# A change to a kernel

A Trainium2 kernel in raw Bass. Each change is traced through the code before it is run; then its result is given, and at the end why.

## The kernel

This version passes the check below. Parts that the changes do not touch are left out, as marked.

~~~python
from contextlib import ExitStack
import concourse.bass as bass
from concourse import mybir
ALU = mybir.AluOpType
ACT = mybir.ActivationFunctionType
AX_X = mybir.AxisListType.X
F32 = mybir.dt.float32
F16 = mybir.dt.float16
BF16 = mybir.dt.bfloat16
I32 = mybir.dt.int32
U16 = mybir.dt.uint16
U32 = mybir.dt.uint32
P = 128
EPS = 1e-5
SLOPE = 0.2
TOP_K = 2
FFN_ROWS = 256
SLOTS = 3
RUN = 2 * SLOTS
GROUP = 8
BODY = 16
QUARTER = 4
# ... lines 23 to 26 left out
def gnn_moe_kernel(nc, x, src, dst, g_w1, g_b1, g_w2, g_b2, wa1, ba1, wa2, ba2,
                   w_gate, b_gate, f_w1, f_b1, f_w2, f_b2, out):
    N, D = x.shape
    (E,) = src.shape
    X, _, H = f_w1.shape
    KD, KH = D // P, H // P
    REAL = ceil_div(N, P)
    LAST = N - (REAL - 1) * P
    NB = ceil_div(REAL, 2) * 2
# ... lines 36 to 38 left out
    COLS = ceil_div(EC, GROUP) * GROUP
    def tiles_for(cols):
        return (cols * P + REAL * (P - 1)) // P
    WA = 304
    WB = COLS - WA
    WB_REAL = EC - WA
    TA = ceil_div(tiles_for(WA), BODY) * BODY
    TB = ceil_div(tiles_for(WB_REAL), BODY) * BODY
    TMAX = max(TA, TB)
# ... lines 48 to 50 left out
    PARTS = ((0, WA, TA), (WA, WB, TB))
# ... lines 52 to 54 left out
    ROW = D + 1
# ... lines 56 to 58 left out
    with ExitStack() as ctx:
        def sb(name, shape, dt=F32):
            return ctx.enter_context(nc.sbuf_tensor(name, shape, dt))
        def sem(name):
            return ctx.enter_context(nc.semaphore(name))
        banks = [ctx.enter_context(nc.psum_tensor(f"bank{i}", [P, 512], F32)) for i in range(8)]
        acc = sb("acc", [P, NB, D])
        ident = sb("ident", [P, P])
        ones = sb("ones", [P, P])
# ... lines 68 to 70 left out
        below = sb("below", [P, P])
        mean2 = sb("mean2", [P, NB])
        spread = sb("spread", [P, NB])
        rstd = sb("rstd", [P, NB])
        shift = sb("shift", [P, NB])
        row_f = sb("row_f", [P, TMAX])
        part = [dict(
            sender=sb(f"sender{n}", [P, t + BODY], I32), receiver=sb(f"receiver{n}", [P, t]),
            block=sb(f"block{n}", [P, t], I32)) for n, (_, _, t) in enumerate(PARTS)]
        a1row = sb("a1row", [P, NB, P])
        ring = sb("ring", [P, BODY, ROW])
# ... lines 82 to 87 left out
        def cut(shape, dt=F32, region=None):
            n = 1
            for m in shape:
                n *= m
            words = ceil_div(n * (2 if dt in (F16, BF16) else 4), 32) * 8
            if region is None:
                region, at = arena, used
            else:
                region, at = region
            a = region[:, at[0]:at[0] + words]
            at[0] += words
            a = (a if dt == F32 else a.bitcast(dt))[:, 0:n]
            if len(shape) == 2:
                a = a.rearrange("p (a b) -> p a b", a=shape[0])
            if len(shape) == 3:
                a = a.rearrange("p (a b c) -> p a b c", a=shape[0], b=shape[1])
            return a
# ... lines 105 to 116 left out
        sel = cut([NB, P], BF16)
        below16 = cut([P], BF16)
        mask = [cut([COLS], BF16) for _ in range(2)]
        a1flat = a1row[:, :, :].rearrange("p b m -> p (b m)")
        count_f, scan_f, ones_row = (a1flat[:, n * COLS:(n + 1) * COLS] for n in range(3))
        carry_i, digit_i = (a1flat[:, n * COLS:(n + 1) * COLS].bitcast(I32) for n in (3, 4))
        carry = [cut([COLS], BF16) for _ in range(3)]
        first_rows = cut([P], F16)
        after = cut([TMAX], F16)
        small = cut([16])
# ... lines 127 to 138 stand in the diff
        hot1 = [cut([P, GROUP], F16) for _ in range(2)]
        hot2 = [cut([P, GROUP], F16) for _ in range(2)]
        tile_hot = [cut([GROUP, TMAX], F16) for _ in range(2)]
        out_v1 = cut([TMAX])
        out_v2 = cut([TMAX], I32)
        out_hi = cut([TMAX], I32)
        used[0] = 0
        W1 = [cut([KD, H]) for _ in range(3)]
        W2 = [cut([KH, D]) for _ in range(3)]
        b2all = cut([X, D])
        hT = [cut([KH, FFN_ROWS]) for _ in range(2)]
        tiles = (a1flat, [0])
        xg = [cut([2, D], region=tiles) for _ in range(2)]
        xgT = [cut([KD, FFN_ROWS], region=tiles) for _ in range(2)]
        yo = [cut([2, D], region=tiles) for _ in range(2)]
        back = cut([4, 2, D], region=tiles)
        b1T = sb("b1T", [P, X * KH])
        b1raw = sb("b1raw", [X * KH, P])
        wg = sb("wg", [P, KD, X])
        bg = sb("bg", [P, X])
        yn = ring[:, :, :].rearrange("p a b -> p (a b)")[:, 0:8 * D].rearrange("p (a b) -> p a b", a=8)
# ... lines 160 to 173 left out
        et = sb("et", [P, 6, X])
        eti = sb("eti", [P, X], I32)
        posk_f = sb("posk_f", [P, NB])
        posk = sb("posk", [P, NB, TOP_K], I32)
        placesk = sb("placesk", [P, 4, TOP_K], I32)
        zeros = ring[:, :, :].rearrange("p a b -> p (a b)")[:, 0:4 * D]
        ecmp = sb("ecmp", [P, FT, X])
# ... lines 181 to 187 stand in the diff
                n[0] += 1
                ins.then_inc(s, 1)
                eng.wait_ge(s, n[0])
            return link
        def flat(ap):
            return ap.rearrange("p a b -> p (a b)")
# ... lines 194 to 197 left out
        s_x = [sem(f"x_loaded{n}") for n in range(5)]
        s_w = sem("weights_loaded")
        s_e = sem("edges_loaded")
        XG = [0, 12, 24, 36, REAL - 1]
        with nc.Block() as block:
            @block.vector
            def _(dve):
                nc.vector.memset(src_i[:, FULL:COLS], DEAD)
                nc.vector.memset(dst_i[:, FULL:COLS], 0)
                nc.vector.memset(acc[:, REAL - 1:NB, :], 0.0)
# ... lines 208 to 213 stand in the diff
                nc.vector.memset(unit[:, P:P + 1], 1.0).then_inc(s_const, 1)
            @block.sync
            def _(sp):
                sp.wait_ge(s_const, 2)
                for dram, tile in ((src, src_i), (dst, dst_i)):
                    sp.dma_start(tile[:, 0:FULL], dram[0:FULL * P].rearrange("(p j) -> p j", p=P)).then_inc(s_e, 16)
                    sp.dma_start(tile[0:TAIL, FULL:FULL + 1],
                                 dram[FULL * P:E].rearrange("(p j) -> p j", j=1)).then_inc(s_e, 16)
                for n in range(4):
                    a, b = XG[n], XG[n + 1]
                    sp.dma_start(acc[:, a:b, :], x[a * P:b * P, :].rearrange("(b p) d -> p b d", p=P)).then_inc(s_x[n], 16)
                sp.dma_start(acc[0:LAST, REAL - 1, :], x[(REAL - 1) * P:N, :]).then_inc(s_x[4], 16)
            @block.scalar
# ... lines 227 to 233 stand in the diff
                act.dma_start(bg[:, :], b_gate.partition_broadcast(P)).then_inc(s_w, 16)
                act.dma_start(b1raw[:, :], f_b1.rearrange("e (k p) -> (e k) p", p=P)).then_inc(s_w, 16)
            @block.gpsimd
            def _(pool):
                link = chain(pool, "pool_constants")
                for n, (_, _, t) in enumerate(PARTS):
                    nc.gpsimd.memset(part[n]["sender"][:, t:t + BODY], 0)
                nc.gpsimd.memset(sel, 1.0)
                nc.gpsimd.memset(first_rows, 1.0)
                nc.gpsimd.memset(below[:, :], 1.0)
                nc.gpsimd.memset(below16, 1.0)
                nc.gpsimd.memset(valid[:, :], 1.0)
                nc.gpsimd.memset(ident[:, :], 1.0)
                link(nc.gpsimd.iota(tmp_i, [[1, COLS]], base=0, channel_multiplier=0))
                nc.gpsimd.tensor_copy(iota_16[:, :], tmp_i[:, 0:TMAX])
                nc.gpsimd.tensor_copy(row_f[:, :], tmp_i[:, 0:TMAX])
                nc.gpsimd.tensor_copy(iota_m, tmp_i[:, 0:P].unsqueeze(2).to_broadcast([P, P, GROUP]))
                nc.gpsimd.tensor_copy(iota_1[:, :], tmp_i[:, 1:P + 1])
                nc.gpsimd.affine_select(out=sel, in_=sel, pattern=[[-1, NB], [0, P]], base=0, channel_multiplier=1,
                                        compare_op=ALU.is_equal, fill=0.0)
                nc.gpsimd.affine_select(out=first_rows, in_=first_rows, pattern=[[0, P]], base=REAL - 1,
                                        channel_multiplier=-1, compare_op=ALU.is_gt, fill=0.0)
                nc.gpsimd.affine_select(out=below[:, :], in_=below[:, :], pattern=[[1, P]], base=0,
                                        channel_multiplier=-1, compare_op=ALU.is_gt, fill=0.0)
                nc.gpsimd.affine_select(out=below16, in_=below16, pattern=[[1, P]], base=0,
# ... lines 259 to 261 left out
                link(nc.gpsimd.affine_select(out=ident[:, :], in_=ident[:, :], pattern=[[-1, P]], base=0,
                                             channel_multiplier=1, compare_op=ALU.is_equal, fill=0.0))
        s_mask = sem("mask_ready")
# ... lines 265 to 267 left out
        s_base = sem("bases_ready")
        s_cmp = sem("ends_compared")
        s_blk = sem("tile_blocks_ready")
        s_carry = sem("carries_ready")
        s_rank = sem("ranks_ready")
        s_ranked = sem("ranks_taken")
        s_bn = sem("moments_taken")
        s_var = sem("variance_ready")
        s_sd = sem("deviation_ready")
        s_xn = sem("xn_ready")
        s_acc = sem("xn_added")
# ... lines 279 to 294 stand in the diff
                nc.vector.bn_stats(flat(stats[:, bass.ds(b, 1), :]), flat(acc[:, bass.ds(b, 1), :])).then_inc(s_bn, 1)
            dve.wait_ge(s_bn, NB * (done + 1))
            nc.vector.tensor_tensor(mean2[:, :], stats[:, :, 1], stats[:, :, 4], ALU.add)
            nc.vector.tensor_tensor(rstd[:, :], stats[:, :, 2], stats[:, :, 5], ALU.add)
            link(nc.vector.tensor_tensor(spread[:, :], stats[:, :, 1], stats[:, :, 4], ALU.subtract))
            link(nc.vector.scalar_tensor_tensor(out=spread[:, :], in0=spread[:, :], scalar=0.25, in1=spread[:, :],
                                                op0=ALU.mult, op1=ALU.mult))
            link(nc.vector.scalar_tensor_tensor(out=rstd[:, :], in0=rstd[:, :], scalar=1.0 / D, in1=spread[:, :],
                                                op0=ALU.mult, op1=ALU.add))
# ... lines 304 to 311 stand in the diff
                pool.sem_inc(s_acc, 2)
                with pool.Fori(0, NB // 2) as b_2:
                    b = b_2 * 2
                    for u in range(2):
                        pool.wait_ge(s_xn, b + (u + 1))
                        a = acc[:, bass.ds(b + u, 1), :].rearrange("p b d -> p (b d)")
                        nc.gpsimd.tensor_tensor(a, a, xn[:, u, :], ALU.add).then_inc(s_acc, 1)
            @block.vector
            def _(dve):
                link = chain(dve, "dve_keys")
                shift_and = nc.vector.tensor_scalar
                dve.sem_inc(s_ranked, 2)
                dve.sem_inc(s_xij, 2)
                dve.wait_ge(s_e, 64)
                link(shift_and(tmp_i, src_i, 7, None, ALU.arith_shift_right))
                link(nc.vector.tensor_copy(block16, tmp_i))
                link(shift_and(tmp_i, dst_i, 3, None, ALU.arith_shift_right))
                link(nc.vector.tensor_scalar(v1_16, tmp_i, 1.0, None, ALU.add))
                link(shift_and(src_i, src_i, P - 1, None, ALU.bitwise_and))
                link(shift_and(dst_i, dst_i, 7, 7, ALU.bitwise_and, ALU.arith_shift_left))
# ... lines 332 to 342 stand in the diff
                for n, (c0, w, t) in enumerate(PARTS):
                    link(nc.vector.tensor_tensor_scan(out=scan_f[:, c0:c0 + w], data0=ones_row[:, 0:w],
                                                      data1=count_f[:, c0:c0 + w], initial=0.0,
                                                      op0=ALU.mult, op1=ALU.add))
                    link(nc.vector.tensor_scalar(small_i[:, n:n + 1], scan_f[:, c0 + w - 1:c0 + w], float(P - 1), None, ALU.add))
                    link(shift_and(small_i[:, n:n + 1], small_i[:, n:n + 1], 7, None, ALU.arith_shift_right))
                    link(nc.vector.tensor_copy(small[:, n:n + 1], small_i[:, n:n + 1]))
# ... lines 350 to 356 stand in the diff
                    link(nc.vector.tensor_scalar(carry_i[:, c0:c0 + w], scan_f[:, c0:c0 + w], small[:, 6 + n:7 + n],
                                                 None, ALU.add))
                for d in range(3):
                    link(shift_and(digit_i, carry_i, 127 << (7 * d), None, ALU.bitwise_and))
                    link(nc.vector.tensor_copy(carry[d], digit_i))
                nc.vector.memset(small[:, 14:15], 0.0).then_inc(s_carry, 1)
                for n, (c0, w, t) in enumerate(PARTS):
                    nc.vector.tensor_scalar(after[:, 0:t], row_f[:, 0:t], small[:, 4 + n:5 + n], None,
# ... lines 365 to 371 stand in the diff
                    dve.sem_inc(s_dve, 1)
                    for c, (a, z) in enumerate(RANK_CUTS):
                        last = nc.vector.copy_predicated(pos_f[:, a:z], mask[slot][:, a:z].bitcast(U16),
# ... lines 375 to 448 stand in the diff
                pe.sem_inc(s_xnT, 2)
                pe.sem_inc(s_a1b, 2)
                for c, (a, z) in enumerate(RANK_CUTS):
                    nc.tensor.matmul(banks[c][:, 0:z - a], unit[:, 0:P], iota_16[:, 0:z - a], start=True, stop=False)
                with pe.Fori(0, NB // 2) as b_2:
                    b = b_2 * 2
                    for u in range(2):
                        pe.wait_ge(s_mask, b + (u + 1))
                        pe.sem_inc(s_pe, 1)
                        for c, (a, z) in enumerate(RANK_CUTS):
                            mm = nc.tensor.matmul(banks[c][:, 0:z - a], unit[:, bass.ds(P - u - b, P)], mask[u][:, a:z],
                                                  start=False, stop=False)
                        mm.then_inc(s_counted, 1)
                for c, (a, z) in enumerate(RANK_CUTS):
# ... lines 463 to 509 stand in the diff
                sp.dma_start(xs.rearrange("(p a r) d -> p a (r d)", p=P, a=per),
                             zeros.unsqueeze(1).to_broadcast([P, per, 4 * D])).then_inc(s_xs0, 16)
                sp.sem_inc(s_dot, 2)
                with sp.Fori(0, NB // 2) as b_2:
                    b = b_2 * 2
                    for u in range(2):
                        sp.wait_ge(s_xij, b + (u + 3))
                        sp.dma_start(table[bass.ds((b + u) * P, P), :], xij[:, u, 0, :]).then_inc(s_tab[u], 16)
                    for u in range(2):
                        sp.wait_ge(s_tab[u], 8 * b + 16)
                        sp.sem_inc(s_dot, 1)
# ... lines 521 to 526 left out
        SORT_BANKS = ((0, 1), (2, 4))
        def one_hots(dve, n, g, slot):
            c0, w, t = PARTS[n]
            done = PARTS[0][1] // GROUP if n else 0
            at = g + (done + 1)
            cols = g * GROUP + (c0)
            dve.wait_ge(s_moved, at)
            def rep(a):
                return a[:, bass.ds(cols, GROUP)].unsqueeze(1).to_broadcast([P, P, GROUP])
            nc.vector.tensor_tensor(hot[slot], iota_m, rep(posl_16), ALU.is_equal).then_inc(s_lone, 1)
            for c in range(GROUP):
                nc.vector.tensor_scalar(tile_hot[slot][:, c, 0:t], iota_16[:, 0:t], post_f[:, bass.ds(cols + c, 1)], None,
                                        ALU.is_equal)
            dve.wait_ge(s_lone, at)
            nc.vector.tensor_tensor(hot1[slot], hot[slot], rep(v1_16), ALU.mult)
            nc.vector.tensor_tensor(hot2[slot], hot[slot], rep(v2_16), ALU.mult).then_inc(s_hot, 1)
        def move(pe, n, g, slot):
            done = PARTS[0][1] // GROUP if n else 0
            pe.wait_ge(s_hot, g + (done + 1))
            for c in range(GROUP):
                for v, h in enumerate((hot1, hot2)):
                    for k, (a, z) in enumerate(CUTS[n]):
                        mm = nc.tensor.matmul(banks[SORT_BANKS[n][v] + k][:, 0:z - a], h[slot][:, :, c],
                                              tile_hot[slot][:, c, a:z], start=False, stop=False)
            mm.then_inc(s_moved, 1)
        def open_or_close(n, first):
            for v in range(2):
                for k, (a, z) in enumerate(CUTS[n]):
                    mm = nc.tensor.matmul(banks[SORT_BANKS[n][v] + k][:, 0:z - a], unit[:, 0:P], iota_16[:, 0:z - a],
                                          start=first, stop=not first)
            mm.then_inc(s_opened if first else s_sorted, 1)
        def decode(dve, link, n):
            dve.wait_ge(s_sorted, n + 1)
            t = PARTS[n][2]
            for k, (a, z) in enumerate(CUTS[n]):
                link(nc.vector.tensor_copy(out_v1[:, a:z], banks[SORT_BANKS[n][0] + k][:, 0:z - a]))
                link(nc.vector.tensor_copy(out_v2[:, a:z], banks[SORT_BANKS[n][1] + k][:, 0:z - a]))
            link(nc.vector.tensor_scalar(out_hi[:, 0:t], out_v2[:, 0:t], 7, None, ALU.arith_shift_right))
            link(nc.vector.tensor_scalar(out_v2[:, 0:t], out_v2[:, 0:t], P - 1, None, ALU.bitwise_and))
            link(nc.vector.scalar_tensor_tensor(out=part[n]["receiver"][:, :], in0=out_v1[:, 0:t], scalar=1.0,
                                                in1=out_v2[:, 0:t], op0=ALU.min, op1=ALU.add))
            link(nc.vector.tensor_scalar(out_v1[:, 0:t], out_v1[:, 0:t], -1.0, 0.0, ALU.add, ALU.max))
            link(nc.vector.scalar_tensor_tensor(out=part[n]["sender"][:, 0:t], in0=out_v1[:, 0:t], scalar=8.0,
                                                in1=out_hi[:, 0:t], op0=ALU.mult, op1=ALU.add))
        with nc.Block() as block:
# ... lines 572 to 580 left out
            def _(pe):
                pe.sem_inc(s_moved, 2)
# ... lines 583 to 598 left out
        def gather(pool, n, i, done):
            for q in range(QUARTERS):
                pool.wait_ge(s_sum, i * BODY + (q * QUARTER + done + QUARTER))
                pool.wait_ge(s_place, i * QUARTERS + (q + done // QUARTER + 1 + QUARTERS * n))
                pool.sem_inc(s_dummy, 1)
# ... lines 604 to 607 left out
        def stage_places(n, q, t0):
            nc.scalar.copy(places[:, q, :], part[n]["sender"][:, bass.ds(t0, QUARTER)]).then_inc(s_place, 1)
        def gates(act, regs, n, i, done):
            for q in range(QUARTERS):
                t0 = i * BODY + q * QUARTER
                blocks = loaded(act, regs, n, t0)
                act.wait_ge(s_row[q], i * (16 * QUARTER) + (16 * QUARTER * (done // BODY + 1)))
                stage_places(n, q, t0 + BODY)
                for u in range(QUARTER):
                    act.wait_ge(s_lhs, t0 + (done + u + 1))
                    nc.scalar.activation(gate[:, u, :], flat(a1row[:, bass.ds(blocks[u], 1), :]), ACT.Sigmoid,
                                         bias=ring[:, q * QUARTER + u, D:ROW]).then_inc(s_gate, 1)
        def lhs_and_add(dve, regs, n, i, done, between):
            for q in range(QUARTERS):
                t0 = i * BODY + q * QUARTER
                blocks = loaded(dve, regs, n, t0)
                def make(u):
                    dve.wait_ge(s_gate, t0 + (done + u + 1))
                    dve.wait_ge(s_sum, t0 + (done + u + 13))
                    nc.vector.scalar_tensor_tensor(out=lhs[:, u, :], in0=iota_1[:, :],
                                                   scalar=part[n]["receiver"][:, bass.ds(t0 + u, 1)], in1=gate[:, u, :],
                                                   op0=ALU.is_equal, op1=ALU.mult).then_inc(s_lhs, 1)
                def add(u):
                    dve.wait_ge(s_sum, t0 + (done + u + 17))
                    dve.wait_ge(s_add, t0 + (done + u + 4))
                    a = flat(acc[:, bass.ds(blocks[u], 1), :])
                    nc.vector.tensor_tensor(a, a, sums[u][:, 0:D], ALU.add).then_inc(s_add, 1)
# ... lines 635 to 641 left out
        def tile_sums(pe, n, i, done, between):
            for q in range(QUARTERS):
                t0 = i * BODY + q * QUARTER
                for u in range(QUARTER):
                    pe.wait_ge(s_lhs, t0 + (done + u + 5))
                    pe.wait_ge(s_add, t0 + (done + u + 1))
# ... lines 648 to 652 left out
        with nc.Block() as block:
# ... lines 654 to 665 left out
            def _(dve):
                link = chain(dve, "dve_decode1")
                regs = [dve.alloc_register(f"dve_block{u}") for u in range(QUARTER)]
                dve.sem_inc(s_lhs, 4)
                dve.sem_inc(s_add, 4)
# ... lines 671 to 680 left out
            def _(pe):
                pe.sem_inc(s_sum, 16)
# ... lines 683 to 726 left out
        with nc.Block() as block:
            @block.vector
            def _(dve):
                link = chain(dve, "dve_route")
                dve.sem_inc(s_logit, 2)
                moments(dve, link, 1)
                with dve.Fori(0, NB // 2) as b_2:
                    b = b_2 * 2
                    for u in range(2):
                        dve.wait_ge(s_ynT, b + (u + 1))
                        normalized(u, bass.ds(b + u, 1)).then_inc(s_yn, 1)
# ... lines 738 to 754 left out
                nc.vector.tensor_tensor(diff[:, :], top[:, 0, :], top[:, 1, :], ALU.subtract).then_inc(s_diff, 1)
# ... lines 756 to 762 left out
                for e in range(X):
                    last = nc.vector.tensor_tensor_scan(out=esc[:, e, :], data0=ones[:, 0:NB], data1=ehs[:, e, :],
# ... lines 765 to 791 left out
            def _(act):
                act.sem_inc(s_ynTc, 2)
                act.wait_ge(s_b1, 1)
                nc.scalar.copy(b1T[:, :], banks[5][:, 0:X * KH]).then_inc(s_b1c, 1)
                act.wait_ge(s_var, 2)
                nc.scalar.activation(rstd[:, :], rstd[:, :], ACT.Sqrt).then_inc(s_sd, 1)
                with act.Fori(0, NB // 2) as b_2:
                    b = b_2 * 2
                    for u in range(2):
                        act.wait_ge(s_ynT, b + (u + 3))
                        nc.scalar.copy(ynT[:, u * KD:(u + 1) * KD, :],
                                       banks[u][:, 0:KD * P].rearrange("p (k m) -> p k m", k=KD)).then_inc(s_ynTc, 1)
                act.wait_ge(s_diff, 1)
                nc.scalar.activation(wk[0][:, :], diff[:, :], ACT.Sigmoid)
                nc.scalar.activation(wk[1][:, :], diff[:, :], ACT.Sigmoid, scale=-1.0).then_inc(s_wk, 1)
            @block.tensor
            def _(pe):
                pe.sem_inc(s_ynT, 2)
                nc.tensor.transpose(banks[5][:, 0:X * KH], b1raw[:, :], ident[0:X * KH, 0:X * KH]).then_inc(s_b1, 1)
                with pe.Fori(0, NB // 2) as b_2:
                    b = b_2 * 2
                    for u in range(2):
                        pe.wait_ge(s_yn, b + (u + 1))
                        pe.wait_ge(s_ynTc, b + (u + 1))
                        for k in range(KD):
                            mm = nc.tensor.transpose(banks[u][:, k * P:(k + 1) * P], yn[:, u, k * P:(k + 1) * P], ident[:, :])
                        mm.then_inc(s_ynT, 1)
                    for u in range(2):
                        pe.wait_ge(s_ynTc, b + (u + 3))
                        for k in range(KD):
                            mm = nc.tensor.matmul(banks[7][:, bass.ds((b + u) * X, X)], ynT[:, u * KD + k, :], wg[:, k, :],
                                                  start=(k == 0), stop=(k == KD - 1))
                        mm.then_inc(s_logit, 1)
                pe.wait_ge(s_etot, 1)
                nc.tensor.matmul(banks[6][:, 0:X], below[:, :], etot[:, :], start=True, stop=True)
                nc.tensor.matmul(banks[6][:, X:2 * X], ones[:, :], etot[:, :], start=True, stop=True).then_inc(s_eoff, 1)
# ... lines 828 to 830 left out
        with nc.Block() as block:
            @block.vector
            def _(dve):
                def stage(b, u):
                    dve.wait_ge(s_sfree, b + (u + 1))
                    nc.vector.tensor_copy(placesk[:, u, :], flat(posk[:, bass.ds(b + u, 1), :]))
                    normalized(u, bass.ds(b + u, 1)).then_inc(s_tok, 1)
# ... lines 838 to 845 left out
            def _(pool):
                def send(u, rows):
                    for k in range(TOP_K):
                        pool.indirect_dma_start(out=xs[:, :],
                                                out_offset=bass.IndirectOffsetOnAxis(ap=placesk[0:rows, u, k:k + 1], axis=0),
                                                in_=yn[0:rows, u, :], in_offset=None).then_inc(s_sent[u], 16)
                with pool.Fori(0, (REAL - 1) // 4) as b_4:
                    b = b_4 * 4
                    for u in range(4):
                        pool.wait_ge(s_tok, b + (u + 1))
                        pool.sem_inc(s_dummy, 1)
# ... lines 857 to 860 left out
            def _(sp):
                sp.sem_inc(s_sfree, 4)
                with sp.Fori(0, (REAL - 1) // 4) as b_4:
                    b = b_4 * 4
                    for u in range(4):
                        sp.wait_ge(s_sent[u], 8 * b + 16 * TOP_K)
                        sp.sem_inc(s_sfree, 1)
# ... lines 868 to 875 left out
        HB = 4
# ... lines 877 to 880 left out
        def each_tile(eng, step, first=0):
# ... lines 882 to 889 left out
        with nc.Block() as block:
            @block.sync
            def _(sp):
                sp.dma_start(flat(b2all), f_b2.rearrange("e d -> (e d)").partition_broadcast(P)).then_inc(s_b2, 16)
                def load(t, j):
                    rows, w = j % 2, j % SLOTS
# ... lines 896 to 905 left out
                    sp.dma_start(xg[rows], rows_of.rearrange("(s p) d -> p s d", p=P)).then_inc(s_xg[rows], 16)
                each_tile(sp, load)
            @block.tensor
            def _(pe):
                pe.sem_inc(s_mm2, SLOTS)
                def up(t, j):
                    u, w = j % 2, j % SLOTS
                    pe.wait_ge(s_xg[u], t * 8 + 16 * (j // 2 + 1))
                    for k in range(KD):
                        for s in range(2):
                            mm = nc.tensor.transpose(banks[0][:, k * FFN_ROWS + s * P:k * FFN_ROWS + (s + 1) * P],
                                                     xg[u][:, s, k * P:(k + 1) * P], ident[:, :])
                    mm.then_inc(s_xT, 1)
                    pe.wait_ge(s_wl[w], t // SLOTS * 32 + 32 * (j // SLOTS + 1))
                    pe.wait_ge(s_xTc, t + (j + 1))
                    for h in range(KH):
                        pe.wait_ge(s_gelu, t * KH + (KH * j + h + 1))
                        for k in range(KD):
                            mm = nc.tensor.matmul(banks[1 + h % HB][:, 0:FFN_ROWS],
                                                  W1[w][:, k, h * P:(h + 1) * P], xgT[u][:, k, :],
                                                  start=(k == 0), stop=(k == KD - 1))
                        mm.then_inc(s_mm1, 1)
                def down(t, j):
# ... lines 929 to 931 left out
                    for s in range(2):
                        for h in range(KH):
                            mm = nc.tensor.matmul(banks[5 + u][:, s * D:(s + 1) * D], hT[u][:, h, s * P:(s + 1) * P],
                                                  W2[w][:, h, :], start=(h == 0), stop=(h == KH - 1))
                    mm.then_inc(s_mm2, 1)
# ... lines 937 to 943 left out
            def _(act):
                act.sem_inc(s_gelu, HB)
                def gelus(t, j):
                    e = act.value_load(expert[0:1, at(t, j)], min_val=0, max_val=X - 1)
                    act.wait_ge(s_mm2, t + (j + 2))
                    for h in range(KH):
                        act.wait_ge(s_mm1, t * KH + (KH * j + h + 1))
                        nc.scalar.activation(hT[j % 2][:, h, :], banks[1 + h % HB][:, 0:FFN_ROWS],
                                             ACT.Gelu, bias=b1T[:, bass.ds(e * KH + h, 1)]).then_inc(s_gelu, 1)
                each_tile(act, gelus)
            @block.vector
            def _(dve):
                dve.sem_inc(s_yo, 2)
                dve.wait_ge(s_b2, 16)
                def turn(t, j):
                    dve.wait_ge(s_xT, t + (j + 1))
                    nc.vector.tensor_copy(flat(xgT[j % 2]), banks[0][:, :]).then_inc(s_xTc, 1)
                def finish(t, j):
# ... lines 962 to 964 left out
                    nc.vector.tensor_tensor(yo[j % 2], banks[5 + j % 2][:, :].rearrange("p (s d) -> p s d", s=2),
                                            b2all[:, bass.ds(e, 1), :].to_broadcast([P, 2, D]), ALU.add).then_inc(s_yo, 1)
# ... lines 967 to 973 left out
            def _(pool):
                pool.sem_inc(s_yofree, 2)
                with pool.Fori(0, FT // 2) as t_2:
                    t = t_2 * 2
                    for u in range(2):
                        pool.wait_ge(s_yo, t + (u + 3))
                        pool.sem_inc(s_dummy, 1)
                        pool.dma_start(os[bass.ds((t + u) * FFN_ROWS, FFN_ROWS), :].rearrange("(s p) d -> p s d", p=P),
                                       yo[u]).then_inc(s_st[u], 16)
                    for u in range(2):
                        pool.wait_ge(s_st[u], t * 8 + 16)
                        pool.sem_inc(s_yofree, 1)
# ... lines 986 to 991 left out
        with nc.Block() as block:
            @block.gpsimd
            def _(pool):
# ... lines 995 to 999 left out
                with pool.Fori(0, (REAL - 1) // 4) as b_4:
                    b = b_4 * 4
                    for u in range(4):
                        pool.wait_ge(s_stage, b + (u + 1))
                        pool.sem_inc(s_dummy, 1)
# ... lines 1005 to 1008 left out
            def _(dve):
                def stage(b, u):
                    dve.wait_ge(s_ofree, b + (u + 1))
                    nc.vector.tensor_copy(placesk[:, u, :], flat(posk[:, bass.ds(b + u, 1), :])).then_inc(s_stage, 1)
                def mix(u, rows, b, at, n):
                    dve.wait_ge(s_back[u], n)
                    a = flat(acc[0:rows, b, :])
                    nc.vector.scalar_tensor_tensor(out=back[0:rows, u, 0, :], in0=back[0:rows, u, 0, :], scalar=wk[0][0:rows, b],
                                                   in1=a, op0=ALU.mult, op1=ALU.add).then_inc(s_mix, 1)
                    dve.wait_ge(s_mix, at)
                    nc.vector.scalar_tensor_tensor(out=back[0:rows, u, 1, :], in0=back[0:rows, u, 1, :], scalar=wk[1][0:rows, b],
                                                   in1=back[0:rows, u, 0, :], op0=ALU.mult, op1=ALU.add).then_inc(s_res, 1)
# ... lines 1021 to 1030 left out
            def _(sp):
                sp.sem_inc(s_ofree, 4)
                with sp.Fori(0, (REAL - 1) // 4) as b_4:
                    b = b_4 * 4
                    for u in range(4):
                        sp.wait_ge(s_res, b + (u + 1))
                        sp.dma_start(out[bass.ds((b + u) * P, P), :], back[:, u, 1, :]).then_inc(s_out[u], 16)
                    for u in range(4):
                        sp.wait_ge(s_out[u], 4 * b + 16)
                        sp.sem_inc(s_ofree, 1)
# ... lines 1041 to 1061 left out
~~~

## The check

Each version is built for the chip and then run in the instruction-level simulator with its race detector on. The run must end, and the outputs must be finite and agree with the reference within bounds. A version can fail by a data race, a semaphore race, a deadlock, NaN or inf, wrong values, a read of memory that it has not written, or a refusal by the build. The simulator fills memory that was never written with NaN and refuses most reads of bytes that still belong to an earlier tile.

## Change 1, to the kernel above

~~~diff
--- before.py
+++ after.py
@@ -127,12 +127,16 @@
         small_i = cut([16], I32)
         wcat = cut([KD, 2 * D])
         bcat = cut([2 * D])
+        brest = cut([2 * D])
+        bias3 = cut([2 * D], BF16)
+        bpart = cut([2 * D], BF16)
+        ones16 = cut([P], BF16)
         wa = cut([2, D])
         ba = cut([2])
         xn = cut([2, D])
         xt = cut([2, KD, P])
         xij = cut([2, 2, ROW])
-        junk = cut([2, D])
+        junk = cut([2, 2, D])
         a1diag = cut([4, P])
         used[0] = after_sort
         hot = [cut([P, GROUP], F16) for _ in range(2)]
@@ -181,7 +185,6 @@
         esum = sb("esum", [P, FT])
         expert = sb("expert", [P, FT], I32)
         fresh = sb("fresh", [P, FT], I32)
-        a1col = sb("a1col", [P, NB])
         def chain(eng, name):
             s, n = sem(name), [0]
             def link(ins):
@@ -208,6 +211,8 @@
                 nc.vector.memset(ones[:, :], 1.0)
                 nc.vector.memset(zeros, 0.0)
                 nc.vector.memset(ones_row, 1.0)
+                nc.vector.memset(ones16, 1.0)
+                nc.vector.memset(bias3, 0.0)
                 nc.vector.memset(unit, 0.0)
                 nc.vector.memset(pos_f, -1.0).then_inc(s_const, 1)
                 dve.wait_ge(s_const, 1)
@@ -227,7 +232,7 @@
             def _(act):
                 for n, (w, b, wv, bv) in enumerate(((g_w2, g_b2, wa2, ba2), (g_w1, g_b1, wa1, ba1))):
                     act.dma_start(wcat[:, :, n * D:(n + 1) * D], w.rearrange("(k p) n -> p k n", p=P)).then_inc(s_w, 16)
-                    act.dma_start(bcat[0:1, n * D:(n + 1) * D], b.rearrange("(a n) -> a n", a=1)).then_inc(s_w, 16)
+                    act.dma_start(bcat[:, n * D:(n + 1) * D], b.partition_broadcast(P)).then_inc(s_w, 16)
                     act.dma_start(wa[:, n, :], wv.partition_broadcast(P)).then_inc(s_w, 16)
                     act.dma_start(ba[:, n:n + 1], bv.partition_broadcast(P)).then_inc(s_w, 16)
                 act.dma_start(wg[:, :, :], w_gate.rearrange("(k p) e -> p k e", p=P)).then_inc(s_w, 16)
@@ -279,16 +284,15 @@
         s_xnT = sem("xn_transposed")
         s_xt = sem("xt_ready")
         s_lin = sem("linear_ready")
-        s_xij = sem("xij_ready")
+        s_xij = sem("table_row_ready")
         s_dot = sem("dots_ready")
-        s_a2 = sem("table_row_ready")
         s_tab = [sem(f"table_stored{u}") for u in range(2)]
-        s_diag = sem("a1_spread")
+        s_leaky = sem("leaky_and_dots")
+        s_fifth = sem("fifth_ready")
         s_a1r = sem("a1_row_copied")
         s_a1b = sem("a1_broadcast")
-        s_a1c = sem("a1row_ready")
         s_xs0 = sem("xs_zeroed")
-        s_zero = sem("zeros_ready")
+        s_scaled = sem("scale_and_shift_ready")
         RANK_CUTS = ((0, WA), (WA, COLS))
         def moments(dve, link, done):
             with dve.Fori(0, NB) as b:
@@ -304,8 +308,9 @@
             nc.vector.tensor_scalar(rstd[:, :], rstd[:, :], EPS, None, ALU.add).then_inc(s_var, 1)
             dve.wait_ge(s_sd, done + 1)
             link(nc.vector.reciprocal(rstd[:, :], rstd[:, :]))
-            link(nc.vector.scalar_tensor_tensor(out=shift[:, :], in0=mean2[:, :], scalar=-0.5, in1=rstd[:, :],
-                                                op0=ALU.mult, op1=ALU.mult))
+            nc.vector.scalar_tensor_tensor(out=shift[:, :], in0=mean2[:, :], scalar=-0.5, in1=rstd[:, :],
+                                           op0=ALU.mult, op1=ALU.mult).then_inc(s_scaled, 1)
+            dve.wait_ge(s_scaled, done + 1)
         with nc.Block() as block:
             @block.gpsimd
             def _(pool):
@@ -332,11 +337,20 @@
                 link(nc.vector.tensor_tensor(v2_16, src_i, dst_i, ALU.add))
                 def make_mask(b, slot):
                     nc.vector.tensor_scalar(mask[slot], block16, b, None, ALU.is_equal).then_inc(s_mask, 1)
+                for n in range(5):
+                    dve.wait_ge(s_x[n], 16)
+                dve.wait_ge(s_w, 176)
+                for row in (0, 32, 64):
+                    src_of = bcat if row == 0 else brest
+                    link(nc.vector.tensor_copy(bpart, src_of))
+                    link(nc.vector.tensor_copy(bias3[row:row + 1, :], src_of[row:row + 1, :]))
+                    link(nc.vector.tensor_tensor(brest, src_of, bpart, ALU.subtract))
                 with dve.Fori(0, NB // 2) as b_2:
                     b = b_2 * 2
                     for u in range(2):
                         dve.wait_ge(s_counted, b + (u + 1))
                         make_mask(row_f[:, bass.ds(b + u, 1)], u)
+                moments(dve, link, 0)
                 dve.wait_ge(s_cnt, 1)
                 nc.vector.tensor_copy(count_f[:, WA:COLS], banks[1][:, 0:WB])
                 link(nc.vector.tensor_copy(count_f[:, 0:WA], banks[0][:, 0:WA]))
@@ -350,7 +364,7 @@
                 nc.vector.memset(small[:, 15:16], 0.0).then_inc(s_tiles, 1)
                 link(nc.vector.tensor_tensor(scan_f, scan_f, count_f, ALU.subtract))
                 dve.wait_ge(s_base, 1)
-                link(nc.vector.tensor_copy(small[:, 2:4], banks[6][:, 0:2]))
+                link(nc.vector.tensor_copy(small[:, 2:4], banks[2][:, 0:2]))
                 link(nc.vector.tensor_tensor(small[:, 4:6], small[:, 2:4], small[:, 0:2], ALU.add))
                 link(nc.vector.tensor_scalar(small[:, 6:8], small[:, 2:4], float(P), None, ALU.mult))
                 for n, (c0, w, t) in enumerate(PARTS):
@@ -365,7 +379,7 @@
                                             ALU.is_ge).then_inc(s_cmp, 1)
                     dve.wait_ge(s_blk, n + 1)
                     for k, (a, z) in enumerate(CUTS[n]):
-                        link(nc.vector.tensor_copy(part[n]["block"][:, a:z], banks[6 + k][:, 0:z - a]))
+                        link(nc.vector.tensor_copy(part[n]["block"][:, a:z], banks[2 + k][:, 0:z - a]))
                 def take(k, slot):
                     dve.wait_ge(s_rank, k)
                     dve.wait_ge(s_mask, k + NB)
@@ -375,74 +389,81 @@
                                                          banks[2 + 2 * slot + c][:, 0:z - a])
                     last.then_inc(s_ranked, 1)
                     dve.wait_ge(s_ranked, k + 2)
+                def rows(b, u):
+                    dve.wait_ge(s_fifth, b + (u + 1))
+                    dve.wait_ge(s_dot, b + (u + 1))
+                    o = banks[u][:, :].rearrange("p (s d) -> p s d", s=2)
+                    nc.vector.tensor_tensor(xij[:, u, :, 0:D], o, junk[:, u, :, :], ALU.max).then_inc(s_leaky, 1)
+                    dve.wait_ge(s_leaky, b * 2 + (2 * u + 1))
+                    for side in range(2):
+                        last = nc.vector.tensor_tensor_reduce(out=junk[:, u, side, :], in0=xij[:, u, side, 0:D],
+                                                              in1=wa[:, side, :], scale=1.0, scalar=ba[:, side:side + 1],
+                                                              op0=ALU.mult, op1=ALU.add, accum_out=xij[:, u, side, D:ROW])
+                    last.then_inc(s_leaky, 1)
+                    dve.wait_ge(s_leaky, b * 2 + (2 * u + 2))
+                    dve.wait_ge(s_a1b, b + (u + 1))
+                    nc.vector.tensor_scalar(a1diag[:, u, :], ident[:, :], xij[:, u, 1, D:ROW], None,
+                                            ALU.mult).then_inc(s_xij, 1)
+                def turn(b, last=False):
+                    make_mask(row_f[:, bass.ds(b + 1, 1)], 1)
+                    take(b + 1, 0)
+                    if not last:
+                        make_mask(row_f[:, bass.ds(b + 2, 1)], 0)
+                    take(b + 2, 1)
+                    for u in range(2):
+                        rows(b, u)
                 make_mask(row_f[:, 0:1], 0)
                 with dve.Fori(0, (NB - 2) // 2) as b_2:
-                    b = b_2 * 2
-                    make_mask(row_f[:, bass.ds(b + 1, 1)], 1)
-                    take(b + 1, 0)
-                    make_mask(row_f[:, bass.ds(b + 2, 1)], 0)
-                    take(b + 2, 1)
-                make_mask(row_f[:, NB - 1:NB], 1)
-                take(NB - 1, 0)
-                take(NB, 1)
+                    turn(b_2 * 2)
+                turn(NB - 2, last=True)
                 link(nc.vector.tensor_copy(tmp_i, pos_f))
                 link(shift_and(src_i, tmp_i, P - 1, None, ALU.bitwise_and))
                 link(shift_and(dst_i, tmp_i, 7, None, ALU.arith_shift_right))
                 link(nc.vector.tensor_copy(posl_16, src_i))
                 link(nc.vector.tensor_copy(post_f, dst_i))
-                for n in range(5):
-                    dve.wait_ge(s_x[n], 16)
-                dve.wait_ge(s_w, 176)
-                moments(dve, link, 0)
-                nc.vector.memset(small[:, 13:14], 0.0).then_inc(s_zero, 1)
-                def normalize(b, u):
-                    dve.wait_ge(s_acc, b + (u + 1))
-                    dve.wait_ge(s_xnT, b + (u + 1))
-                    nc.vector.tensor_scalar(xn[:, u, :], flat(acc[:, bass.ds(b + u, 1), :]), rstd[:, bass.ds(b + u, 1)],
-                                            shift[:, bass.ds(b + u, 1)], ALU.mult, ALU.add).then_inc(s_xn, 1)
-                def rows(b, u):
-                    dve.wait_ge(s_lin, b + (u + 1))
-                    dve.wait_ge(s_dot, b + (u + 1))
-                    o = banks[u][:, :].rearrange("p (s d) -> p s d", s=2)
-                    nc.vector.tensor_scalar(junk, o, SLOPE, None, ALU.mult).then_inc(s_diag, 1)
-                    dve.wait_ge(s_diag, 4 * b + (4 * u + 1))
-                    nc.vector.tensor_tensor(xij[:, u, :, 0:D], o, junk, ALU.max).then_inc(s_diag, 1)
-                    dve.wait_ge(s_diag, 4 * b + (4 * u + 2))
-                    for side in range(2):
-                        nc.vector.tensor_tensor_reduce(out=junk[:, side, :], in0=xij[:, u, side, 0:D], in1=wa[:, side, :],
-                                                       scale=1.0, scalar=ba[:, side:side + 1], op0=ALU.mult, op1=ALU.add,
-                                                       accum_out=xij[:, u, side, D:ROW]).then_inc(s_diag, 1)
-                    dve.wait_ge(s_diag, 4 * b + (4 * u + 4))
-                    nc.vector.tensor_copy(a1col[:, bass.ds(b + u, 1)], xij[:, u, 1, D:ROW]).then_inc(s_xij, 1)
-                with dve.Fori(0, NB // 2) as b_2:
-                    b = b_2 * 2
-                    for u in range(2):
-                        normalize(b, u)
-                    for u in range(2):
-                        rows(b, u)
-                dve.wait_ge(s_xij, NB + 2)
-                with dve.Fori(0, NB // 2) as b_2:
-                    b = b_2 * 2
-                    for u in range(2):
-                        dve.wait_ge(s_a1b, b + (u + 1))
-                        nc.vector.tensor_scalar(a1diag[:, u, :], ident[:, :], a1col[:, bass.ds(b + u, 1)], None,
-                                                ALU.mult).then_inc(s_a1c, 1)
             @block.scalar
             def _(act):
                 act.sem_inc(s_xt, 2)
-                act.sem_inc(s_a1r, 2)
+                act.sem_inc(s_a1r, 1)
                 act.wait_ge(s_var, 1)
                 nc.scalar.activation(rstd[:, :], rstd[:, :], ACT.Sqrt).then_inc(s_sd, 1)
-                with act.Fori(0, NB // 2) as b_2:
-                    b = b_2 * 2
-                    for u in range(2):
-                        act.wait_ge(s_xnT, b + (u + 3))
-                        nc.scalar.copy(xt[:, u, :, :], banks[2 + u][:, 0:KD * P].rearrange("p (k m) -> p k m", k=KD)).then_inc(s_xt, 1)
-                with act.Fori(0, NB // 2) as b_2:
-                    b = b_2 * 2
-                    for u in range(2):
-                        act.wait_ge(s_a1b, b + (u + 3))
-                        nc.scalar.copy(flat(a1row[:, bass.ds(b + u, 1), :]), banks[4 + u][:, 0:P]).then_inc(s_a1r, 1)
+                act.wait_ge(s_scaled, 1)
+                def normalize(b, u):
+                    act.wait_ge(s_acc, b + (u + 1))
+                    act.wait_ge(s_xnT, b + (u + 1))
+                    nc.scalar.activation(xn[:, u, :], flat(acc[:, bass.ds(b + u, 1), :]), ACT.Identity,
+                                         scale=rstd[:, bass.ds(b + u, 1)], bias=shift[:, bass.ds(b + u, 1)]).then_inc(s_xn, 1)
+                def copy_xt(b, u):
+                    act.wait_ge(s_xnT, b + (u + 3))
+                    nc.scalar.copy(xt[:, u, :, :], banks[6][:, u * D:(u + 1) * D].rearrange("p (k m) -> p k m", k=KD)
+                                   ).then_inc(s_xt, 1)
+                def fifth(b, u):
+                    act.wait_ge(s_lin, b + (u + 1))
+                    act.wait_ge(s_xij, b + (u + 1))
+                    nc.scalar.mul(junk[:, u, :, :], banks[u][:, :].rearrange("p (s d) -> p s d", s=2), SLOPE).then_inc(s_fifth, 1)
+                def copy_a1(b, u):
+                    act.wait_ge(s_a1b, b + (u + 3))
+                    nc.scalar.copy(flat(a1row[:, bass.ds(b + u, 1), :]), banks[7][:, 0:P]).then_inc(s_a1r, 1)
+                def turn(b, first=False, last=False):
+                    for u in range(2):
+                        if not last:
+                            normalize(b + 2, u)
+                    for u in range(2):
+                        fifth(b, u)
+                        if not last:
+                            copy_xt(b + 2, u)
+                        if not first:
+                            copy_a1(b - 2, u)
+                for u in range(2):
+                    normalize(0, u)
+                for u in range(2):
+                    copy_xt(0, u)
+                turn(0, first=True)
+                with act.Fori(0, (NB - 4) // 2) as b_2:
+                    turn(b_2 * 2 + 2)
+                turn(NB - 2, last=True)
+                for u in range(2):
+                    copy_a1(NB - 2, u)
             @block.tensor
             def _(pe):
                 pe.sem_inc(s_counted, 2)
@@ -463,47 +484,57 @@
                     mm = nc.tensor.matmul(banks[c][:, 0:z - a], unit[:, 0:P], iota_16[:, 0:z - a], start=False, stop=True)
                 mm.then_inc(s_cnt, 1)
                 pe.wait_ge(s_tiles, 1)
-                nc.tensor.matmul(banks[6][:, 0:2], below[:, :], small[:, 0:2], start=True, stop=True).then_inc(s_base, 1)
+                nc.tensor.matmul(banks[2][:, 0:2], below[:, :], small[:, 0:2], start=True, stop=True).then_inc(s_base, 1)
                 pe.wait_ge(s_carry, 1)
                 for n, (c0, w, t) in enumerate(PARTS):
                     pe.wait_ge(s_cmp, n + 1)
                     for k, (a, z) in enumerate(CUTS[n]):
-                        mm = nc.tensor.matmul(banks[6 + k][:, 0:z - a], first_rows, after[:, a:z], start=True, stop=True)
+                        mm = nc.tensor.matmul(banks[2 + k][:, 0:z - a], first_rows, after[:, a:z], start=True, stop=True)
                     mm.then_inc(s_blk, 1)
-                with pe.Fori(0, NB // 2) as b_2:
-                    b = b_2 * 2
-                    for u in range(2):
-                        pe.wait_ge(s_mask, b + (NB + u + 1))
-                        pe.wait_ge(s_ranked, b + (u + 1))
-                        for c, (a, z) in enumerate(RANK_CUTS):
-                            o = banks[2 + 2 * u + c][:, 0:z - a]
-                            nc.tensor.matmul(o, below16, mask[u][:, a:z], start=True, stop=False)
-                            for d in range(3):
-                                mm = nc.tensor.matmul(o, flat(sel[:, bass.ds(b + u, 1), :]), carry[d][:, a:z],
-                                                      start=False, stop=(d == 2))
-                        mm.then_inc(s_rank, 1)
-                pe.wait_ge(s_ranked, NB + 2)
-                with pe.Fori(0, NB // 2) as b_2:
-                    b = b_2 * 2
-                    for u in range(2):
-                        pe.wait_ge(s_xn, b + (u + 1))
-                        pe.wait_ge(s_xt, b + (u + 1))
-                        for k in range(KD):
-                            mm = nc.tensor.transpose(banks[2 + u][:, k * P:(k + 1) * P], xn[:, u, k * P:(k + 1) * P], ident[:, :])
-                        mm.then_inc(s_xnT, 1)
-                    for u in range(2):
-                        pe.wait_ge(s_xt, b + (u + 3))
-                        pe.wait_ge(s_xij, b + (u + 1))
-                        for k in range(KD):
-                            nc.tensor.matmul(banks[u][:, :], xt[:, u, k, :], wcat[:, k, :], start=(k == 0), stop=False)
-                        nc.tensor.matmul(banks[u][:, :], ones[0:1, :], bcat[0:1, :], start=False, stop=True).then_inc(s_lin, 1)
-                pe.wait_ge(s_blk, len(PARTS))
-                with pe.Fori(0, NB // 2) as b_2:
-                    b = b_2 * 2
-                    for u in range(2):
-                        pe.wait_ge(s_a1c, b + (u + 1))
-                        pe.wait_ge(s_a1r, b + (u + 1))
-                        nc.tensor.matmul(banks[4 + u][:, 0:P], ones[:, :], a1diag[:, u, :], start=True, stop=True).then_inc(s_a1b, 1)
+                def ranks(b, u):
+                    pe.wait_ge(s_mask, b + (NB + u + 1))
+                    pe.wait_ge(s_ranked, b + (u + 1))
+                    for c, (a, z) in enumerate(RANK_CUTS):
+                        o = banks[2 + 2 * u + c][:, 0:z - a]
+                        nc.tensor.matmul(o, below16, mask[u][:, a:z], start=True, stop=False)
+                        for d in range(3):
+                            mm = nc.tensor.matmul(o, flat(sel[:, bass.ds(b + u, 1), :]), carry[d][:, a:z],
+                                                  start=False, stop=(d == 2))
+                    mm.then_inc(s_rank, 1)
+                def transposes(b, u):
+                    pe.wait_ge(s_xn, b + (u + 1))
+                    pe.wait_ge(s_xt, b + (u + 2))
+                    for k in range(KD):
+                        mm = nc.tensor.transpose(banks[6][:, u * D + k * P:u * D + (k + 1) * P],
+                                                 xn[:, u, k * P:(k + 1) * P], ident[:, :])
+                    mm.then_inc(s_xnT, 1)
+                def linears(b, u):
+                    pe.wait_ge(s_xt, b + (u + 3))
+                    pe.wait_ge(s_xij, b + (u + 1))
+                    for k in range(KD):
+                        nc.tensor.matmul(banks[u][:, :], xt[:, u, k, :], wcat[:, k, :], start=(k == 0), stop=False)
+                    nc.tensor.matmul(banks[u][:, :], ones16[0:96, :], bias3[0:96, :], start=False, stop=True).then_inc(s_lin, 1)
+                def spread_a1(b, u):
+                    pe.wait_ge(s_xij, b + (u + 3))
+                    pe.wait_ge(s_a1r, b + (u + 1))
+                    nc.tensor.matmul(banks[7][:, 0:P], ones[:, :], a1diag[:, u, :], start=True, stop=True).then_inc(s_a1b, 1)
+                def turn(b, first=False, last=False):
+                    for u in range(2):
+                        ranks(b, u)
+                    for u in range(2):
+                        linears(b, u)
+                        if not last:
+                            transposes(b + 2, u)
+                        if not first:
+                            spread_a1(b - 2, u)
+                for u in range(2):
+                    transposes(0, u)
+                turn(0, first=True)
+                with pe.Fori(0, (NB - 4) // 2) as b_2:
+                    turn(b_2 * 2 + 2)
+                turn(NB - 2, last=True)
+                for u in range(2):
+                    spread_a1(NB - 2, u)
             @block.sync
             def _(sp):
                 per = FT * FFN_ROWS // P * D // (4 * D)
~~~

### Trace

1. Hunks in order.
- Cuts: new `brest`, `bias3`, `bpart`, `ones16`; `junk` grows to `[2, 2, D]`.
- `a1col` goes.
- First block: DVE memsets of `ones16` and `bias3`.
- ACT loads `bcat` on all partitions.
- Semaphores: `s_a2`, `s_diag`, `s_a1c`, `s_zero` go; `s_leaky`, `s_fifth`, `s_scaled` come.
- `moments`: `shift` increments `s_scaled`, which DVE waits on.
- DVE: the x and weight waits, a bias split and `moments` move up.
- Base and block sums move from banks 6, 7 to 2, 3.
- DVE merges `rows` into the rank loop; ACT takes normalization and the 0.2 scaling; PE merges ranks, linears, transposes and the a1 spread, with transposes in bank 6 and the spread in bank 7.

2. Space. A 512-column bank split `s=2` gives D = 256. The growth is 2048 + 1024 + 1024 + 256 + 2048 = 6400 bytes. The arena size is in a left-out line, so no total can be formed; the cuts from `sel` to `a1diag` are consecutive with no reset between them, so the new names overlap none of those.

3. Bias split. Eleven DMAs of 16 make the 176 that DVE awaits. Row 0 stores bf16(b), then `brest = b - bpart`; row 32 stores bf16 of the rest and reduces `brest` in place; row 64 stores the third part. Each step is linked. Are unwritten rows read by `bias3[0:96, :]`? `nc.vector.memset(bias3, 0.0)` writes them in the earlier block. The contraction over 96 partitions adds three bf16 parts and 93 zeros, so the bias is near fp32. Both operands are bf16 from partition 0, accumulating into an fp32 PSUM group whose `start` is on k = 0. PE reaches `linears` only after `s_mask` passes NB, which DVE increments after the links and the weight wait; that also covers `wcat`.

4. `moments` moved up. DVE reaches `s_var` 1; ACT takes Sqrt and increments `s_sd`; DVE inverts `rstd` under a link, writes `shift`, and `s_scaled` becomes 1. ACT waits `s_scaled, 1` before normalizing, so both operands have landed. The second use waits for 2, from a second increment. `acc` is loaded by then, since the five `s_x` waits precede it. Placement of `stats` is left out; nothing printed aliases it.

5. Banks 2 and 3. The base matmul writes bank 2; DVE copies it before `s_carry`, which PE awaits before the first block sum. The n = 1 sum waits `s_cmp` 2, issued after the linked n = 0 copies. Could `ranks(0, 0)` overwrite block sums still being read? It waits `s_mask` NB+1, and that mask follows the last linked copy. Banks 0 and 1 are drained before `s_tiles`.

6. First trip, ACT and PE. `s_acc`, `s_xnT`, `s_xt`, `s_xij`, `s_a1b` and `s_ranked` start at 2, `s_a1r` at 1. `normalize(0,0)` and `(0,1)` pass and give `s_xn` 2. `transposes(0,0)` needs `s_xt` 2 and passes; `transposes(0,1)` needs 3, given by `copy_xt(0,0)` once `s_xnT` is 3. So halves of bank 6 are never written and read together. `copy_xt(0,1)` makes `s_xt` 4. PE then runs ranks 0 and 1 (masks NB+1, NB+2), `linears(0,0)` (`s_xt` 3, `s_xij` 1), `transposes(2,0)` (`s_xt` 4, `s_xn` 3), `linears(0,1)` and `transposes(2,1)` (`s_xt` 5). ACT gives `s_xn` 3 and 4 before `fifth(0,0)`, then `copy_xt(2,0)` gives 5. No circle forms here.

7. First trip, DVE. `take(1,0)` and `take(2,1)` need `s_rank` 1 and 2, and masks NB+1, NB+2, both already made. `rows(0,0)` needs `s_fifth` 1, `s_dot` 1 (initial 2) and `s_a1b` 1. `s_leaky` is 1 after the max and 2 after the second reduction; `rows(0,1)` expects 3 and 4. For general b these are 2b+2u+1 and 2b+2u+2, matching two increments per row. The max reads one PSUM operand, which the PSUM page of the Trainium skill permits.

8. Middle trip, b = 2. PE: `ranks(2,0)` needs mask NB+3, made in DVE's turn 0, and `s_ranked` 3. `ranks(2,1)` needs mask NB+4, made at the start of DVE's turn 2. `linears(2,0)` needs `s_xij` 3, from `rows(0,0)`. `transposes(4,0)` needs `s_xn` 5, from ACT's turn 2, whose predecessors depend only on PE's turn 0. `spread_a1(0,0)` needs `s_xij` 3 and `s_a1r` 1. It gives `s_a1b` 3, which `rows(2,0)` and `copy_a1(0,0)` need. ACT reaches that copy after `fifth(2,0)` (`s_lin` 3) and `copy_xt(4,0)` (`s_xnT` 7), both earlier on PE. `spread_a1(0,1)` needs `s_a1r` 2, from that copy. The circle is open.

9. Last trip. DVE makes one mask before the loop, NB-2 inside it and one in the last turn: NB, so `take(NB, 1)` sees 2·NB. PE's closing `spread_a1(NB-2, 1)` needs `s_xij` NB+2, the total after NB rows; `copy_a1(NB-2, 1)` needs `s_a1b` NB+2. SP's last wait on `s_xij`, for NB+2, is met.

10. Reuse. Is `xn[u]` overwritten early? `normalize(b+2,u)` needs `s_acc` and `s_xnT` b+u+3, so Pool and PE have finished row b+u. Is `xt[u]`? `copy_xt(b+2,u)` waits for `transposes(b+2,u)`, issued behind `linears(b,u)`; the TensorE page says matmuls complete in program order. `junk[u]` and bank u: `fifth(b,u)` and `linears(b,u)` wait `s_xij` b+u+1, past the earlier row's last reduction. DVE reads bank u only after `s_fifth`, so ACT and DVE do not meet in a bank. `xij[u]` is rewritten after `s_dot` b+u+1, which SP raises only after the stored row's DMA count. `a1diag[u]` waits for `s_a1b`; bank 7 alternates through `s_a1r`.

11. `a1row` aliases `count_f`, `scan_f`, `ones_row`, `carry_i` and `digit_i`, and ACT now writes it during the rank loop. The first `copy_a1` follows `s_xij` 3, by which time DVE has finished with all five views; `carry`, which PE still reads, is a separate cut. This closes too.

12. Side 0's reduction carries no increment; only side 1's does. VectorE is strict FIFO per the TensorE page, and SP's store sits behind `s_leaky` 2b+2u+2 and then the later `a1diag` operation. The removed semaphores have no printed user left; the hidden lines are said to be untouched.

13. No fault survives. The riskiest new access is ACT's write of `a1row` over the sort scratch; `pe.wait_ge(s_xij, b + (u + 3))` before the spread, then `act.wait_ge(s_a1b, b + (u + 3))`, close it. Remaining doubt rests on the unprinted arena size and the mixed fp32 and bf16 accumulation group. The version should pass.

Verdict before the run: it passes the check (chance of passing: 82 in 100).

### Result

The version passed the check.

## Why change 1 passed

A near version failed with a data race:

~~~text
PsumBankConflict: PSUM bank conflict (core 0): DVE READ(bank6) and the earlier PE WRITE(bank6) both use PSUM bank 6, partitions 0-31, and nothing orders them: the earlier instruction is PE instruction #110 and engine DVE is only synchronized with PE instructions through #108.
Prior Instruction I-620 :  PE Matmult out=[dt.float32@bank6_set+128:[[512, 128], [1, 128]]] in=[dt.float32@ident_set:[[128, 128], [1, 128]], dt.float32@arena_set+14984:[[19968, 128], [1, 128]]] start_tensor_calc=True stop_tensor_calc=True is_transpose=True tile_size=(128, 128) tile_position=(0, 0)  update:S[xn_transposed]++1
[cut]
~~~

From that version to this one:

~~~diff
--- before.py
+++ after.py
@@ -365,5 +365,5 @@
                 link(nc.vector.tensor_tensor(scan_f, scan_f, count_f, ALU.subtract))
                 dve.wait_ge(s_base, 1)
-                link(nc.vector.tensor_copy(small[:, 2:4], banks[6][:, 0:2]))
+                link(nc.vector.tensor_copy(small[:, 2:4], banks[2][:, 0:2]))
                 link(nc.vector.tensor_tensor(small[:, 4:6], small[:, 2:4], small[:, 0:2], ALU.add))
                 link(nc.vector.tensor_scalar(small[:, 6:8], small[:, 2:4], float(P), None, ALU.mult))
@@ -380,5 +380,5 @@
                     dve.wait_ge(s_blk, n + 1)
                     for k, (a, z) in enumerate(CUTS[n]):
-                        link(nc.vector.tensor_copy(part[n]["block"][:, a:z], banks[6 + k][:, 0:z - a]))
+                        link(nc.vector.tensor_copy(part[n]["block"][:, a:z], banks[2 + k][:, 0:z - a]))
                 def take(k, slot):
                     dve.wait_ge(s_rank, k)
@@ -485,10 +485,10 @@
                 mm.then_inc(s_cnt, 1)
                 pe.wait_ge(s_tiles, 1)
-                nc.tensor.matmul(banks[6][:, 0:2], below[:, :], small[:, 0:2], start=True, stop=True).then_inc(s_base, 1)
+                nc.tensor.matmul(banks[2][:, 0:2], below[:, :], small[:, 0:2], start=True, stop=True).then_inc(s_base, 1)
                 pe.wait_ge(s_carry, 1)
                 for n, (c0, w, t) in enumerate(PARTS):
                     pe.wait_ge(s_cmp, n + 1)
                     for k, (a, z) in enumerate(CUTS[n]):
-                        mm = nc.tensor.matmul(banks[6 + k][:, 0:z - a], first_rows, after[:, a:z], start=True, stop=True)
+                        mm = nc.tensor.matmul(banks[2 + k][:, 0:z - a], first_rows, after[:, a:z], start=True, stop=True)
                     mm.then_inc(s_blk, 1)
                 def ranks(b, u):
~~~

The place most easily broken is the handover of the PSUM banks that hold the block sums. `transposes(0, 0)` stands ahead of every `ranks` call and waits only on `s_xn` and `s_xt`. Neither shows that DVE has copied the last block sums, because ACT can normalize as soon as `moments` is done.

The change puts those sums in `banks[2 + k]`, where the next PE writer is `ranks`. Its `pe.wait_ge(s_mask, b + (NB + u + 1))` needs `make_mask(row_f[:, 0:1], 0)`, which follows the linked copies.

The near version kept the sums in `banks[6 + k]`. The message names PE #110, a transpose into `bank6_set+128` that updates `xn_transposed`, so it is the second transpose of `transposes(0, 0)`. DVE is synchronized only through #108, likely the last block matmul, known to DVE through `s_blk`. The unnamed read is then likely the n = 1 copy into `part[n]["block"]`. The `s_base` copy is ordered before PE goes on by `pe.wait_ge(s_carry, 1)`.

The deciding rule, one bank and partitions with nothing ordering two engines, is in the message; the PSUM page says such collisions raise `PSUM_COLLISION`. In the kernel before the change, `pe.wait_ge(s_ranked, NB + 2)` kept the transposes, then in `banks[2 + u]`, behind the rank reads.

The trace in hindsight. The forecast was right. Step 5 decided it: the `s_mask` NB+1 wait closes banks 2 and 3. The trace did not say why bank 6 had to be emptied: step 6 tested only its halves against `copy_xt`, and step 13 ranked the `a1row` write above this handover.

Step 8 is false in "depend only on PE's turn 0": `normalize(4,0)` also waits for `s_acc` 5, which Pool reaches from 2 after adding rows 0 to 2. The order still holds.

The result settles the doubt on arena size and, for the checker only, the one on the mixed fp32 and bf16 group. Steps 2, 4 and 12 leaned on left-out lines. The unincremented side 0 reduction of step 12 is not run on a chip.

To carry over. When a software pipeline hoists a PE write ahead of a loop, check each PSUM bank it writes for an earlier tenant, and find a wait before the hoisted write that proves the other engine's last read of that bank is done.
